# A change to a kernel

A Trainium2 kernel in raw Bass. Each change is traced through the code before it is run; then its result is given, and at the end why.

## The inputs

The reference program's inputs, by name, type and shape:

~~~text
x: float32 [1, 1024, 128]
ctx_768: float32 [1, 6404, 96]
L0_attn_ln1_w: float32 [4, 128]
L0_attn_conv_w: float32 [4, 128, 4]
L0_attn_conv_b: float32 [4, 128]
L0_attn_wi: float32 [4, 4, 32, 32]
L0_attn_wf: float32 [4, 4, 32, 32]
L0_attn_wz: float32 [4, 4, 32, 32]
L0_attn_wo: float32 [4, 4, 32, 32]
L0_attn_rker: float32 [4, 4, 32, 4, 32]
L0_attn_cell_b: float32 [4, 4, 4, 32]
L0_attn_gn_w: float32 [4, 128]
L0_attn_ln2_w: float32 [4, 128]
L0_attn_ff_up: float32 [4, 128, 336]
L0_attn_ff_down: float32 [4, 168, 128]
L0_attn_post_w: float32 [128]
L0_xattn_Wq: float32 [128, 1024]
L0_xattn_Wk: float32 [96, 1024]
L0_xattn_Wv: float32 [96, 1024]
L0_xattn_Wo: float32 [1024, 128]
L0_xattn_bo: float32 [128]
L0_ffn_router_w: float32 [8, 128]
L0_ffn_W1: float32 [8, 128, 512]
L0_ffn_b1: float32 [8, 512]
L0_ffn_W2: float32 [8, 512, 128]
L0_ffn_b2: float32 [8, 128]
~~~

## The kernel

This version passes the check below. Parts that the changes do not touch are left out, as marked.

~~~python
from contextlib import ExitStack
import numpy as np
import concourse.bass as bass
from concourse import mybir
ALU = mybir.AluOpType
ACT = mybir.ActivationFunctionType
AX_X = mybir.AxisListType.X
F32 = mybir.dt.float32
U32 = mybir.dt.uint32
F16 = mybir.dt.float16
BF16 = mybir.dt.bfloat16
P = 128
# ... lines 13 to 16 left out
G_SCALE = H_SCALE * R_SCALE
# ... lines 18 to 22 left out
T_SCALE = 2.0 ** 10
# ... lines 24 to 29 left out
class Attention:
    N = 512
    HEADS_A_UNIT = 4
    GROUP, GROUPS_KEPT = 4, 3
    C_SCALE = 2.0 ** 4
    QK_SCALE = 2.0 ** 8
    S_SCALE = C_SCALE * QK_SCALE
    M_ONE = 2.0 ** 10
    LN_PROB = 10 * LN2
    def __init__(self, nc, ctx, ctx_inside, dims, blocks_inside):
        self.nc = nc
        S, D, HEADS, DHEAD, NK, DC = dims
        self.S, self.D, self.HEADS, self.DHEAD, self.NK, self.DC = dims
# ... lines 43 to 46 left out
        self.KEYS = [(i, min(i + 512, NK)) for i in range(0, NK, 512)]
        self.MX = self.HEADS_A_UNIT * len(self.KEYS)
        self.UNITS_A_BLOCK = HEADS // self.HEADS_A_UNIT
# ... lines 50 to 54 left out
        self.identa = sb("identa", [P, P])
        self.wo_sb = sb("wo_sb", [DHEAD, HEADS, D])
        self.wq_d = sb("wq_d", [P, HEADS, 2 * DHEAD])
        self.post_w = sb("post_w", [P, D])
        self.ln_prob = sb("ln_prob", [P, 1])
        self.mx = sb("mx", [P, self.HEADS_A_UNIT, len(self.KEYS)])
        self.mxn = sb("mxn", [P, self.HEADS_A_UNIT])
        self.rden = sb("rden", [P, self.HEADS_A_UNIT])
        self.y_unit = sb("y_unit", [P, blocks_inside * U4 + 1, D])
        self.keys_h = sb_inside("keys_h", [DC + 1, KT * P], F16)
        self.vals = sb_inside("vals", [P, KT, DC + 1])
        self.vo_w = sb_inside("vo_w", [DC, HEADS, D])
        self.qk_w = sb_inside("qk_w", [P, HEADS, DC])
        self.pick_den = sb_inside("pick_den", [DC + 1, 1])
        self.qh = sb_inside("qh", [DC + 1, U4, N], F16)
        self.qd_in = sb_inside("qd_in", [P, U4, N], F16)
        self.q2_in = sb_inside("q2_in", [DHEAD + 1, U4, N], F16)
# ... lines 72 to 75 left out
        self.xat = sb_inside("xat", [P, P])
# ... lines 77 to 81 left out
        self.o_sb = sb_inside("o_sb", [DC + 1, N])
    def only_in_plain_chunks(self, ctx):
        D, HEADS, DHEAD, DC, KT = self.D, self.HEADS, self.DHEAD, self.DC, self.KT
# ... lines 85 to 102 left out
def pe_scores(pe, at, bank, j, unit, kept, k):
    first = j % at.GROUP * P
    for i in range(at.HEADS_A_UNIT):
        cols = slice(i * P, (i + 1) * P)
        pe.matmul(bank[0:k, cols], at.kc_in[:, kept, i, first:first + k], at.qd_in[:, unit, cols], start=(i == 0), stop=False,
                  skip_group_check=True)
        mm = pe.matmul(bank[0:k, cols], at.k2_in[:, kept, i, first:first + k], at.q2_in[:, unit, cols], start=False,
                       stop=True, skip_group_check=True)
    return mm
def pe_max_score(pe, at, bank, unit, n):
    i, c = divmod(n, len(at.KEYS))
    a0, a1 = at.KEYS[c]
    return pe.matmul(bank[:, 0:a1 - a0], at.qh[0:at.DC, unit, i * P:(i + 1) * P], at.keys_h[0:at.DC, a0:a1],
                     start=True, stop=True)
def dve_max(at, bank, n):
# ... lines 118 to 129 stand in the diff
    return mm
def pe_project(pe, at, bank, unit):
    for i in range(at.HEADS_A_UNIT):
# ... lines 133 to 149 stand in the diff
    for i in range(at.HEADS_A_UNIT):
        head = bank[:, i * P:(i + 1) * P]
        if i == 0:
            v.tensor_scalar(y, head, at.rden[:, 0:1], None, ALU.mult).then_inc(y_step, 1)
        else:
            dve.wait_ge(y_step, done + i)
            v.scalar_tensor_tensor(out=y, in0=head, scalar=at.rden[:, i:i + 1], in1=y,
                                   op0=ALU.mult, op1=ALU.add).then_inc(y_step if i < at.HEADS_A_UNIT - 1 else bank_read, 1)
def dve_block(dve, at, step, k, d_blk, a_st, a_mv, a_rs, a_nm, a_pw, a_xa, d_xa=None):
# ... lines 159 to 165 left out
    if step in (0, 7):
        v.bn_stats(at.sta[:, :], (at.xa if step else at.xs)[:, :]).then_inc(a_st, 1)
    if step in (1, 8):
        dve.wait_ge(a_st, 2 * k + (1 if step == 1 else 2))
        v.bn_aggr(at.mva[:, :], at.sta[:, :]).then_inc(a_mv, 1)
    if step in (4, 11):
# ... lines 172 to 183 left out
    pool.wait_ge(a_mv, n)
    at.nc.gpsimd.tensor_scalar(at.vra[:, :], at.mva[:, 1:2], 1.0, EPS, ALU.mult, ALU.add).then_inc(a_ve, 1)
    pool.wait_ge(a_ve, n)
    at.nc.gpsimd.tensor_tensor(at.rsa[:, :], at.vra[:, :], at.neg_half[:, :], ALU.pow).then_inc(a_rs, 1)
# ... lines 188 to 193 stand in the diff
        start = [2 * chunk_steps + period * u for u in range(units + 2)]
        assert start[units] <= steps
        self.units = units
# ... lines 197 to 216 stand in the diff
        self.maxes = {}
        for v in range(units):
            window = range(max(asked[v] + 2, start[v] - period - 3), start[v] - 4)
            room = [max(0.02, self.ROOM - vector_load[s % chunk_steps] - special.get(s, 0.0)) for s in window]
            total, so_far, n = sum(room), 0.0, 0
# ... lines 222 to 230 stand in the diff
            self.uses[key] = (bank, count[bank])
            free[bank] = read_at
# ... lines 233 to 248 stand in the diff
        self.group_of = {(u, i): u * groups + i // at.GROUP for u in range(units) for i in range(at.KT)}
        last_tile = {g: s for s, tile in self.scores.items() for g in (self.group_of[tile],)}
        tiles_done = {self.group_of[tile]: tile[0] * at.KT + tile[1] + 1 for tile in sorted(self.group_of)}
        self.groups = units * groups
        self.group_load = {}
        for g in range(self.groups):
            s = last_tile[g - at.GROUPS_KEPT] + 1 if g >= at.GROUPS_KEPT else 0
            if s % chunk_steps in self.T_NO_LOAD:
                s += self.T_NO_LOAD.stop - s % chunk_steps
            self.group_load.setdefault(s, []).append((g, tiles_done[g - at.GROUPS_KEPT] if g >= at.GROUPS_KEPT else 0))
        self.block_step = {}
        for s, b in self.block.items():
            for after, step in ((0, 0), (1, 1), (3, 4), (4, 5), (5, 6), (6, 7), (6, 8), (8, 11)):
                self.block_step.setdefault(s + after, []).append((b, step))
        self.scale = {s + 1: (b, 1) for s, b in self.block.items()}
        self.scale.update({s + 6: (b, 2) for s, b in self.block.items()})
        ends = {b: s + 12 for s, b in self.block.items()}
        self.load = {max(4 * b, -(-ends.get(b - 1, 0) // chunk_steps)): b for b in ends}
        self.store = {ends[b] // chunk_steps: b for b in ends}
# ... lines 268 to 274 stand in the diff
        assert len(steps) <= len(places) and chunks * self.SCALE_TILES >= at.KT
        self.at_step = {s: (what, i // 3) for i, (s, what) in enumerate(zip(places, steps))}
        self.scale = {c * chunk_steps + self.T_SCALE: (c * self.SCALE_TILES, min((c + 1) * self.SCALE_TILES, at.KT))
                      for c in range(chunks) if c * self.SCALE_TILES < at.KT}
        self.query = {c * chunk_steps + self.T_QUERY: (2 * c, 2 * c + 2) for c in range(at.HEADS // 2)}
class ByHead:
    PLACES = (0, 1, 2, 4, 7, 8, 11, 12, 13, 14, 15, 16, 18, 19, 20, 21, 23, 25, 27, 28, 31)
    T_STORE = 18
    TILES_A_STORE = 4
    def __init__(self, at, chunks, chunk_steps):
        self.chunk_steps = chunk_steps
        self.keys = [(pair, a0, min(a0 + 512, at.KT * P)) for pair in range(at.HEADS // 2) for a0 in range(0, at.KT * P, 512)]
        self.values = [(j0 // self.TILES_A_STORE, half, j, j == min(j0 + self.TILES_A_STORE, at.KT) - 1)
                       for j0 in range(0, at.KT, self.TILES_A_STORE) for half in range(2)
                       for j in range(j0, min(j0 + self.TILES_A_STORE, at.KT))]
        self.n_keys, self.total = len(self.keys), len(self.keys) + len(self.values)
        self.v_stores = 2 * -(-at.KT // self.TILES_A_STORE)
        places = [c * chunk_steps + p for c in range(chunks) for p in self.PLACES]
# ... lines 293 to 297 left out
def slstm_stage(nc, x, w, ctx_in, wa, scratch_in, scratch_out, dims, at, first_row, xa_out, keys_out, values_out, ones_out):
    S, D, L, H, K, UP = dims
    DH = D // H
    CH = P // L
# ... lines 302 to 309 left out
    T_BIAS, T_RENEW, T_SHIFT = 13, (17, 19, 21, 22, 26, 27), 28
# ... lines 311 to 314 left out
    with ExitStack() as ctx:
# ... lines 316 to 320 left out
        def sem(name):
            s = ctx.enter_context(nc.semaphore(name))
            sems.append(s)
            return s
# ... lines 325 to 392 left out
        with ExitStack() as c2:
# ... lines 394 to 406 left out
            TG = [c2.enter_context(nc.psum_tensor(f"TG{i}", [P, 4, P], F32)) for i in range(2)]
# ... lines 408 to 428 left out
            with nc.Block() as block:
# ... lines 430 to 486 left out
                def _(a):
                    s = nc.scalar
                    full = (KT - 1) * P
# ... lines 490 to 506 left out
                    for j in range(0, KT, 4):
                        n = min(4, KT - j)
                        a.wait_ge(k_t, j // 4 + 1)
                        s.activation(at.keys_h[0:at.DC, j * P:(j + n) * P], KP[j // 4 % 4][0:at.DC, 0:n * P], ACT.Copy,
                                     scale=at.C_SCALE).then_inc(k_hi0, 1)
# ... lines 512 to 517 left out
                def _(pe):
                    pe.wait_ge(z_diag, 1)
                    pe.wait_ge(z_sel, 1)
                    for l in range(L):
                        if l >= 2:
                            pe.wait_ge(z_ev, l - 1)
                        for g in range(4):
                            last = pe.transpose(TG[l % 2][:, g, :], nat[:, l, g, :], ident[:, :])
# ... lines 526 to 624 left out
        MB = [ps(f"MB{i}", [P, 512]) for i in range(2)]
# ... lines 626 to 630 left out
        h_ready, h_high, parts_ready, k_ready, s_ready = (
            sem(n) for n in ("h_ready", "h_high", "parts_ready", "k_ready", "s_ready"))
        B = {n: sem(n) for n in (
            "st1 mv1 ve1 rs1 nb1 nm1 tp1 xn1 cvr sgt xcr xap xbp "
# ... lines 635 to 642 stand in the diff
        d_blk, d_xa = sem("d_blk"), sem("d_xa")
        w_turn, w_turned, w_qk, w_vo, w_kept = (
            sem(n) for n in ("w_turn", "w_turned", "w_qk", "w_vo", "w_kept"))
# ... lines 646 to 652 stand in the diff
            return ap.unsqueeze(2).broadcast_to([*ap.shape, n])
        def by_layer(ap):
            return ap.rearrange("p (l t) -> p l t", l=L)
        def keep_at(parts, c):
            return keep[parts, bass.ds(c, 1), :].rearrange("p a c -> p (a c)")
        def norm_scale(pool, var, n, scale, eps, var_ready, ve_done, rs_done, k):
            pool.wait_ge(var_ready, k)
            nc.gpsimd.tensor_scalar(vare[:, 0:n], var, scale, eps, ALU.mult, ALU.add).then_inc(ve_done, 1)
# ... lines 661 to 675 left out
        def act_norm(a, src, n, k):
            a.wait_ge(B[f"nb{n}"], k)
            nc.scalar.activation(normed[:, :], src, ACT.Identity, bias=nbias[:, 0:1],
                                 scale=rstd[:, 0:1]).then_inc(B[f"nm{n}"], 1)
# ... lines 680 to 683 left out
        def act_xn(a, k):
            a.wait_ge(B["xn1"], 2 * k - 1)
            a.wait_ge(B["tp1"], k)
            nc.scalar.activation(xn[:, :, K - 1:K - 1 + CH], by_layer(TP[:, 0:P]), ACT.Copy).then_inc(B["xn1"], 1)
        def act_gate_xn(a, pair, k):
            rows = slice(pair * 2 * Q, (pair + 1) * 2 * Q)
            nc.scalar.activation(gx[pair][2 * Q:P, :, :], by_layer(TP[rows, 0:P]), ACT.Copy).then_inc(B["xbp" if pair else "xap"], 1)
        def dve_conv(dve, half, k):
            v = nc.vector
            done = 8 * (k - 1)
            def tap(j):
                return v.tensor_tensor(ca[j][:, :, :], xn[:, :, j:j + CH], bc(conv_w[:, :, j], CH), ALU.mult)
            if half == 0:
# ... lines 697 to 700 left out
                dve.wait_ge(B["cvr"], done + 2)
# ... lines 702 to 768 left out
        def dve_gelu(dve, part, k):
            v = nc.vector
            done = 7 * (k - 1)
# ... lines 772 to 844 left out
        def value_parts(by_head, i):
            group, half, j, _ = by_head.values[i - by_head.n_keys]
# ... lines 847 to 850 left out
        def chunks(base, count, plan=None, by_head=None, weights=None):
            with nc.Block() as block:
                @block.sync
                def _(sp):
                    def store(i):
# ... lines 856 to 861 left out
                        elif by_head.values[i - by_head.n_keys][3]:
                            group, half, j, _ = by_head.values[i - by_head.n_keys]
# ... lines 864 to 921 left out
                    if plan:
                        sp.wait_ge(d_ones, 16)
# ... lines 924 to 942 left out
                def _(a):
# ... lines 944 to 965 left out
                        if t == T_XB:
                            act_gate_xn(a, 1, k)
                    def unit_early(step):
                        if step - 1 in plan.turn:
# ... lines 970 to 995 stand in the diff
                            rows, tile = at.rows(i), u * KT + i
                            a.wait_ge(s_done, tile + 1)
                            s.activation(pf[0:rows, tile % 2, :], SC[tile % 2][0:rows, :], ACT.Exp, scale=1.0 / at.S_SCALE,
                                         bias=at.ln_prob[0:rows, 0:1]).then_inc(p_done, 1)
                        if step in plan.keep:
                            a.wait_ge(pv_done, (plan.keep[step] + 1) * KT)
                            s.activation(at.o_sb[:, :], OA[0:at.DC + 1, :], ACT.Copy).then_inc(o_kept, 1)
                    for p in range(count):
                        g = G[p % 2]
                        for t in range(CH):
                            n = p * CH + t + 1
                            a.wait_ge(pre_ready, n)
                            s.activation(tf[:, :], g[Q:2 * Q, t, :], ACT.Tanh, scale=1.0 / G_SCALE).then_inc(f_ready, 1)
                            s.activation(ei[:, :], g[0:Q, t, :], ACT.Exp, scale=1.0 / G_SCALE).then_inc(i_and_u, 1)
                            s.activation(tz[:, :], g[2 * Q:3 * Q, t, :], ACT.Tanh, scale=1.0 / G_SCALE).then_inc(z_ready, 1)
                            s.activation(to[:, :], g[3 * Q:P, t, :], ACT.Tanh,
                                         scale=1.0 / G_SCALE).then_inc(o_and_r if t < CH - 1 else o_last, 1)
# ... lines 1013 to 1016 left out
                            s.activation(st[2 * Q:3 * Q, :], hb[p % 2][:, t, :], ACT.Copy).then_inc(parts_ready, 1)
                            if plan:
                                unit_late(p * CH + t)
                            if by_head and n - 1 in by_head.at_step:
                                i = by_head.at_step[n - 1]
                                a.wait_ge(k_full, i + 1)
                                if i < by_head.n_keys:
# ... lines 1024 to 1026 left out
                                    s.activation(k_hl[:, i % 2, 0, 0:a1 - a0], SC[i % 2][:, 0:a1 - a0], ACT.Copy).then_inc(k_hi, 1)
                                else:
                                    done, b, hi, _, product = value_parts(by_head, i)
                                    if done >= 2:
                                        a.wait_ge(d_vals[b], 16 * (done // 2))
                                    s.activation(hi, product, ACT.Copy).then_inc(k_hi, 1)
                            if weights and n - 1 in weights.at_step:
                                what, h = weights.at_step[n - 1]
                                if what == "turn":
                                    a.wait_ge(w_turn, h + 1)
                                    s.activation(at.w_turned[:, h % 2, :], MB[0][0:at.DHEAD, 0:P + 2 * at.DC], ACT.Copy).then_inc(w_turned, 1)
                                elif what == "qk":
                                    a.wait_ge(w_qk, h + 1)
                                    s.activation(at.qk_w[:, h, :], MB[1][:, 0:at.DC], ACT.Copy,
                                                 scale=at.QK_SCALE * float(at.DHEAD) ** -0.5).then_inc(w_kept, 1)
                                else:
                                    a.wait_ge(w_vo, h + 1)
                                    s.activation(at.vo_w[:, h, :], MB[1][0:at.DC, 0:D], ACT.Copy,
                                                 scale=1.0 / at.C_SCALE).then_inc(w_kept, 1)
                            if weights and n - 1 in weights.scale:
                                j0, j1 = weights.scale[n - 1]
                                s.activation(at.vals[:, j0:j1, 0:at.DC], at.vals[:, j0:j1, 0:at.DC], ACT.Copy,
                                             scale=at.C_SCALE)
                            if weights and n - 1 == weights.T_PARTS:
                                s.activation(at.wv_h[:, :], at.wv_sb[:, :], ACT.Copy).then_inc(wv_hi, 1)
# ... lines 1052 to 1058 left out
                def _(pe):
# ... lines 1060 to 1079 left out
                    def tile_scores(step):
                        u, i = plan.scores[step]
                        tile = u * KT + i
                        if tile >= 2:
# ... lines 1084 to 1091 stand in the diff
                        kept = group % at.GROUPS_KEPT
                        if i % at.GROUP == 0:
                            pe.wait_ge(d_group[kept], 48 * (group // at.GROUPS_KEPT + 1))
                        pe_scores(pe, at, SC[tile % 2], i, u % at.UNITS_A_BLOCK, kept, at.rows(i)).then_inc(s_done, 1)
                    def tile_values(step):
                        u, i = plan.values[step]
                        rows, tile = at.rows(i), u * KT + i
                        pe.wait_ge(p_done, tile + 1)
                        if i == 0 and u:
                            pe.wait_ge(o_kept, u)
                        pe.matmul(OA[0:at.DC + 1, :], at.vals[0:rows, i, :], pf[0:rows, tile % 2, :], start=(i == 0),
                                  stop=(i == KT - 1)).then_inc(pv_done, 1)
                    def bank_for(key):
                        bank, n = plan.uses[key]
                        if n:
                            pe.wait_ge(mb_read[bank], n)
# ... lines 1108 to 1143 stand in the diff
                    for p in range(count):
                        g = G[p % 2]
                        for t in range(CH):
                            n = p * CH + t
# ... lines 1148 to 1155 left out
                            if plan and n in plan.values:
# ... lines 1157 to 1160 left out
                            if by_head and n in by_head.at_step:
# ... lines 1162 to 1164 left out
                                if i < by_head.n_keys:
                                    pair, a0, a1 = by_head.keys[i]
                                    cols = slice(pair * P, (pair + 1) * P)
# ... lines 1168 to 1172 left out
                                else:
                                    if i == by_head.n_keys:
                                        pe.wait_ge(wv_low, 1)
                                    _, half, j, _ = by_head.values[i - by_head.n_keys]
                                    rows, cols = slice(j * P, (j + 1) * P), slice(half * 512, (half + 1) * 512)
# ... lines 1178 to 1182 left out
                            if weights and n in weights.at_step:
                                what, h = weights.at_step[n]
                                cols = slice(h * at.DHEAD, (h + 1) * at.DHEAD)
# ... lines 1186 to 1203 left out
                def _(dve):
# ... lines 1205 to 1229 left out
                            dve_conv(dve, t - T_XN, k)
                        if t == T_SILU:
                            dve_silu(dve, k)
                        dve_renew(t, base + p + 1, k)
# ... lines 1234 to 1264 stand in the diff
                            v.tensor_scalar(nlo[:, :], cn[:, 1, :], N_LOW, None, ALU.max).then_inc(k_ready, 1)
                        if t == T_RENEW[1]:
                            dve.wait_ge(k_ready, m + 1)
                            v.tensor_scalar(pw[:, :].bitcast(U32), nlo[:, :].bitcast(U32), 0x7F800000, None,
# ... lines 1269 to 1271 left out
                        if t == T_RENEW[2]:
                            dve.wait_ge(k_ready, m + 3)
                            v.tensor_scalar(kd[:, :], ke[:, :], -1.0, float(CH + 127), ALU.mult, ALU.add).then_inc(k_ready, 1)
                            v.reciprocal(nlo[:, :], pw[:, :]).then_inc(k_ready, 1)
                        if t == T_RENEW[3]:
                            dve.wait_ge(k_ready, m + 5)
                            v.tensor_tensor(ks[:, :], kap[:, :], kd[:, :], ALU.add).then_inc(k_ready, 1)
                            v.tensor_tensor(rck[:, :], nlo[:, :], keep_at(slice(0, Q), c), ALU.mult).then_inc(k_ready, 1)
                        if t in T_RENEW[4:]:
                            half = T_RENEW.index(t) - 4
# ... lines 1282 to 1287 left out
                            else:
                                ins.then_inc(k_ready, 1)
                                v.tensor_tensor(kap[:, :], ks[:, :], keep_at(slice(0, Q), c), ALU.mult).then_inc(k_ready, 1)
                    for p in range(count):
                        now = hb[p % 2]
                        for t in range(CH):
# ... lines 1294 to 1303 left out
                            v.reciprocal(rn[:, :], cn[:, 1, :]).then_inc(o_and_r, 1)
# ... lines 1305 to 1397 left out
class Experts:
    def __init__(self, nc, ctx, dims):
        S, D, E, FF = dims
# ... lines 1401 to 1419 left out
def attention_tail(nc, at, ex, ctx_sem, x, scratch_out, first_row, xa_in, first_block, keys_by_head, values_by_head, ones_in, w_ffn, bo):
    S, D, DC, KT, N, MX, UNITS, TILES = at.S, at.D, at.DC, at.KT, at.N, at.MX, at.UNITS_A_BLOCK, at.TILES
    DHEAD, HEADS, NB = at.DHEAD, at.HEADS, TILES - first_block
# ... lines 1423 to 1430 left out
    with ExitStack() as ctx:
# ... lines 1432 to 1435 left out
        def sem(name):
            return ctx_sem.enter_context(nc.semaphore(name))
# ... lines 1438 to 1461 left out
        MB = [ps(f"MT{i}", [P, 512]) for i in range(2)]
        OA = [ps(f"OT{i}", [P, 512]) for i in range(2)]
        XP = ps("XP", [P, 512])
        s_done, p_done, h_dve, l_dve, l_pool, pv_done, o_free = (
            sem(n) for n in ("s_done", "p_done", "h_dve", "l_dve", "l_pool", "pv_done", "o_free"))
        m_done, m_max, m_col, xp_full, xp_read, q_hi, r_den, y_step, y_sum, o_lo, k_one = (
# ... lines 1468 to 1476 left out
        uses = ["turn", ("q", 0), ("q", 1), ("row", 0)]
# ... lines 1478 to 1484 left out
        def spread(j):
            def upto(i):
# ... lines 1487 to 1503 left out
        with nc.Block() as block:
# ... lines 1505 to 1584 left out
            def _(pe):
# ... lines 1586 to 1588 left out
                def queries(h):
                    turn_bank(("q", h))
                    pe.matmul(XP[:, :], at.wq_d[:, h, :], xt[:, :], start=True, stop=True).then_inc(xp_full, 1)
                def maxes(h, ns):
                    for n in ns:
                        done = h * MX + n
# ... lines 1595 to 1603 left out
                def row(h):
# ... lines 1605 to 1610 left out
                def scores(t):
                    g, j = divmod(t, KT)
                    k = at.rows(j)
                    keys = slice(j * P, j * P + k)
# ... lines 1615 to 1643 left out
                for t in range(TOTAL):
# ... lines 1645 to 1674 left out
                    else:
                        pe.wait_ge(p_done, t + 1)
# ... lines 1677 to 1699 left out
            def _(dve):
# ... lines 1701 to 1713 left out
                def queries(h):
                    dve.wait_ge(xp_full, use[("q", h)] + 1)
                    v.tensor_copy(qd[:, h % NK_, :], XP[:, :]).then_inc(q_hi, 1)
                    dve.wait_ge(q_hi, h + 1)
                    v.tensor_tensor(q2[0:DHEAD, h % NK_, :], XP[0:DHEAD, :], qd[0:DHEAD, h % NK_, :],
                                    ALU.subtract).then_inc(xp_read, 1)
                def maxes(h, ns):
                    for n in ns:
                        done = h * MX + n
                        dve.wait_ge(m_done, done + 1)
# ... lines 1724 to 1730 stand in the diff
                                    ALU.mult).then_inc(xp_read, 1)
                def keep_sums(g):
                    dve.wait_ge(pv_done, KT * (g + 1))
# ... lines 1734 to 1741 left out
                def flipped(g):
                    v.reciprocal(at.rden[:, :], o_low[:, :, 0]).then_inc(r_den, 1)
                    dve.wait_ge(xp_full, use[("flip", g)] + 1)
                    v.tensor_copy(o_t[:, :], XP[0:DHEAD, :]).then_inc(xp_read, 1)
                def out(g):
                    dve.wait_ge(r_den, g + 1)
                    dve.wait_ge(xp_full, use[("out", g)] + 1)
                    if g:
                        dve.wait_ge(y_step, (NB - 1) * g)
# ... lines 1751 to 1753 left out
                    for i in range(NB):
                        y, part = y_all[:, first_block + i, :], XP[:, i * P:(i + 1) * P]
                        v.scalar_tensor_tensor(out=y, in0=part, scalar=at.rden[:, i:i + 1], in1=y,
                                               op0=ALU.mult, op1=ALU.add).then_inc(y_step if i < NB - 1 else xp_read, 1)
# ... lines 1758 to 1768 left out
                dve.wait_ge(xp_full, use["turn"] + 1)
# ... lines 1770 to 1775 left out
                for t in range(TOTAL):
                    g, j = divmod(t, KT)
                    k1 = at.rows((t + 1) % KT)
                    if t + 1 < TOTAL and hi_by_vector(t + 1):
                        dve.wait_ge(p_done, t + 2)
# ... lines 1781 to 1839 left out
def experts_stage(nc, ex, identa, w, out, cap):
    S, D, E, FF, TILES, FC = ex.S, ex.D, ex.E, ex.FF, ex.TILES, ex.FC
# ... lines 1842 to 1853 left out
    with ExitStack() as ctx:
        def sb(name, shape, dt=F32):
            return ctx.enter_context(nc.sbuf_tensor(name, shape, dt))
        def sem(name):
            return ctx.enter_context(nc.semaphore(name))
# ... lines 1859 to 1902 left out
        bank = [ctx.enter_context(nc.psum_tensor(f"EB{i}", [P, 512], F32)) for i in range(8)]
# ... lines 1904 to 1927 left out
        def cols(e):
# ... lines 1929 to 1931 left out
        with nc.Block() as block:
# ... lines 1933 to 1970 left out
            def _(a):
# ... lines 1972 to 2014 left out
                done = 0
# ... lines 2016 to 2025 left out
            def _(pe):
# ... lines 2027 to 2051 left out
                def turn(b):
# ... lines 2053 to 2270 left out
def decoder_kernel(nc, t, out):
    _, S, D = t["x"].shape
    NK, DC = t["ctx_768"].shape[1:]
    L, H, DH, _ = t["L0_attn_wi"].shape
    K = t["L0_attn_conv_w"].shape[2]
    UP = t["L0_attn_ff_down"].shape[1]
    E, _, FF = t["L0_ffn_W1"].shape
    DHEAD = 64
# ... lines 2279 to 2313 left out
~~~

## The check

Each version is built for the chip and then run in the instruction-level simulator with its race detector on. The run must end, and the outputs must be finite and agree with the reference within bounds. A version can fail by a data race, a semaphore race, a deadlock, NaN or inf, wrong values, a read of memory that it has not written, or a refusal by the build. The simulator fills memory that was never written with NaN and refuses most reads of bytes that still belong to an earlier tile. The race detector takes semaphore waits and drains, with what follows from them, as order. Queue order serves between TensorE's matmuls and transposes, except in the row-tile case below; on another engine it does not order a compute instruction's write after an earlier compute instruction's read, whatever the distance. It also counts as data races, when nothing orders them, two engines on one PSUM bank and 32-partition quadrant, reads included; two matmuls from different row tiles of one tiling mode into one bank and quadrant; and two Pool instructions in which different Q7 cores both read or both write the same 16 partitions, the cores being counted from each operand's start partition. A wait on an engine's compute instruction covers its earlier compute instructions. Most reads of SBUF or PSUM bytes last written under another tensor's name are refused, padding included.

## Change 1, to the kernel above

~~~diff
--- before.py
+++ after.py
@@ -118,12 +118,10 @@
     i, c = divmod(n, len(at.KEYS))
     a0, a1 = at.KEYS[c]
     return at.nc.vector.tensor_reduce(at.mx[:, i, c:c + 1], bank[:, 0:a1 - a0], AX_X, ALU.max)
-def dve_max_column(at):
-    return at.nc.vector.tensor_reduce(at.mxn[:, :], at.mx[:, :, :], AX_X, ALU.max)
-def pe_max_row(pe, at, bank):
-    for i in range(at.HEADS_A_UNIT):
-        mm = pe.matmul(bank[at.DHEAD:at.DHEAD + 1, i * P:(i + 1) * P], at.mxn[:, i:i + 1], at.identa[:, :], start=True, stop=True)
-    return mm
+def dve_max_column(at, i):
+    return at.nc.vector.tensor_reduce(at.mxn[:, i:i + 1], at.mx[:, i, :], AX_X, ALU.max)
+def pe_max_row(pe, at, bank, i):
+    return pe.matmul(bank[at.DHEAD:at.DHEAD + 1, 0:P], at.mxn[:, i:i + 1], at.identa[:, :], start=True, stop=True)
 def pe_den(pe, at, bank):
     for i in range(at.HEADS_A_UNIT):
         mm = pe.matmul(bank[:, i:i + 1], at.o_sb[:, i * P:(i + 1) * P], at.pick_den[:, :], start=True, stop=True)
@@ -133,17 +131,17 @@
         mm = pe.matmul(bank[:, i * P:(i + 1) * P], at.o_sb[0:at.DC, i * P:(i + 1) * P],
                        at.vo_w[:, unit * at.HEADS_A_UNIT + i, :], start=True, stop=True)
     return mm
-def pe_queries(pe, at, bank, unit):
-    for i in range(at.HEADS_A_UNIT):
-        mm = pe.matmul(bank[0:at.DC, i * P:(i + 1) * P], at.qk_w[:, unit * at.HEADS_A_UNIT + i, :], at.xat[:, :],
-                       start=True, stop=True)
-    return mm
-def pe_head_queries(pe, at, bank, unit):
-    for i in range(at.HEADS_A_UNIT):
-        mm = pe.matmul(bank[:, i * P:(i + 1) * P], at.wq_d[:, unit * at.HEADS_A_UNIT + i, :], at.xat[:, :], start=True, stop=True)
-    return mm
-def dve_q_low(at, bank, unit):
-    return at.nc.vector.tensor_tensor(at.q2_in[0:at.DHEAD, unit, :], bank[0:at.DHEAD, :], at.qd_in[0:at.DHEAD, unit, :],
+def pe_out(pe, at, bank, unit, i):
+    cols = slice(i * P, (i + 1) * P)
+    pe.matmul(bank[:, P:P + 1], at.o_sb[:, cols], at.pick_den[:, :], start=True, stop=True)
+    return pe.matmul(bank[:, 0:P], at.o_sb[0:at.DC, cols], at.vo_w[:, unit * at.HEADS_A_UNIT + i, :], start=True, stop=True)
+def pe_queries(pe, at, bank, unit, i):
+    return pe.matmul(bank[0:at.DC, 0:P], at.qk_w[:, unit * at.HEADS_A_UNIT + i, :], at.xat[:, :], start=True, stop=True)
+def pe_head_queries(pe, at, bank, unit, i):
+    return pe.matmul(bank[:, 0:P], at.wq_d[:, unit * at.HEADS_A_UNIT + i, :], at.xat[:, :], start=True, stop=True)
+def dve_q_low(at, bank, unit, i):
+    cols = slice(i * P, (i + 1) * P)
+    return at.nc.vector.tensor_tensor(at.q2_in[0:at.DHEAD, unit, cols], bank[0:at.DHEAD, 0:P], at.qd_in[0:at.DHEAD, unit, cols],
                                       ALU.subtract)
 def dve_heads_out(dve, at, bank, y, y_step, done, bank_read):
     v = at.nc.vector
@@ -188,6 +186,8 @@
 class Timetable:
     ROOM = 1.15
     T_NO_LOAD = range(15, 20)
+    FOR_QUERIES = (0, 1, 2, 3, 5, 6, 7, 11, 12, 15, 18, 19, 20)
+    FOR_OUT = (1, 2, 4, 7, 8, 14, 15, 18, 21, 27, 31)
     MAX_COST = 0.667
     def __init__(self, at, blocks, steps, chunk_steps, vector_load):
         period, units = at.KT + 1, blocks * at.UNITS_A_BLOCK
@@ -197,20 +197,45 @@
         self.scores = {start[u] + i: (u, i) for u in range(units) for i in range(at.KT)}
         self.values = {s + 1: tile for s, tile in self.scores.items()}
         self.keep = {start[u] + at.KT: u for u in range(units)}
-        self.out = {start[u] + period: u for u in range(units - 1)}
         self.block = {24: 0}
         self.block.update({start[at.UNITS_A_BLOCK * b - 2] - 13: b for b in range(1, blocks)})
         self.turn = {s + 9: b for s, b in self.block.items()}
-        self.queries = {35: 0, 46: 1}
-        self.queries.update({start[v - 2] - 1: v for v in range(2, units)})
-        self.head_queries = {s + 3: v for s, v in self.queries.items()}
-        self.column = {start[v] - 4: v for v in range(units)}
-        self.row = {start[v] - 3: v for v in range(units)}
-        asked = {v: s for s, v in self.queries.items()}
-        special = {s: 1.3 for s in self.out}
-        special.update({s: 0.6 for s in self.column})
+        H = range(at.HEADS_A_UNIT)
+        taken = set(self.turn)
+        def next_free(places, s):
+            while s % chunk_steps not in places or s in taken:
+                s += 1
+            taken.add(s)
+            return s
+        self.queries, self.head_queries, self.out, self.column, self.row = {}, {}, {}, {}, {}
+        asked = {}
+        asked[0] = 34
+        for i in H:
+            self.queries[next_free(range(chunk_steps), 34 + i)] = 0, i
+        for i in H:
+            self.head_queries[next_free(range(chunk_steps), 40 + 5 * i)] = 0, i
+        for i in H:
+            s = next_free(self.FOR_QUERIES, start[0] + 1 + i)
+            self.queries[s] = 1, i
+            asked.setdefault(1, s)
+        for i in H:
+            self.head_queries[next_free(range(chunk_steps), start[0] + 22 + 5 * i)] = 1, i
+        for u in range(units):
+            for i in H:
+                if u:
+                    self.out[next_free(self.FOR_OUT, start[u] + 2 + 10 * i)] = u - 1, i
+            if u + 2 < units:
+                for i in H:
+                    s = next_free(self.FOR_QUERIES, start[u] + 1 + 4 * i)
+                    self.queries[s] = u + 2, i
+                    asked.setdefault(u + 2, s)
+                for i in H:
+                    s = next_free(self.FOR_QUERIES, start[u] + 17 + 5 * i)
+                    assert s < start[u + 1] - 5
+                    self.head_queries[s] = u + 2, i
+        special = {s + 1: 0.55 for s in self.out}
         for s in self.head_queries:
-            special[s + 2] = special.get(s + 2, 0.0) + 0.7
+            special[s + 1] = special.get(s + 1, 0.0) + 0.25
         for s in self.block:
             for i in range(9):
                 special[s + i] = special.get(s + i, 0.0) + 0.35
@@ -222,9 +247,24 @@
             for s, r in zip(window, room):
                 so_far += r
                 upto = at.MX if s == window[-1] else min(at.MX, int(so_far / total * at.MX + 0.5))
+                if s != window[-1]:
+                    upto = min(upto, n + (1 if s in taken else 4))
                 if upto > n:
                     self.maxes.setdefault(s, []).extend((v, i) for i in range(n, upto))
                 n = upto
+            for i in H:
+                last = max(s for s in window if (v, (i + 1) * len(at.KEYS) - 1) in self.maxes.get(s, ()))
+                self.column[last + 1] = v, i
+                s = last + 2
+                while s in taken or len(self.maxes.get(s, ())) > 1:
+                    s += 1
+                assert s < start[v] - 1
+                taken.add(s)
+                self.row[s] = v, i
+            assert n == at.MX
+        for tile in self.queries.values():
+            asked_at = next(s for s, key in self.queries.items() if key == tile)
+            assert asked_at < min(s for s, keys in self.maxes.items() if (tile[0], tile[1] * len(at.KEYS)) in keys)
         self.uses, free, count = {}, [-1.0, -1.0], [0, 0]
         def take(key, read_at):
             bank = 0 if free[0] <= free[1] else 1
@@ -233,16 +273,15 @@
             count[bank] += 1
         for s in range(steps):
             if s in self.out:
-                take(("den", self.out[s]), s + 0.5)
-                take(("out", self.out[s]), s + 0.6)
+                take(("out",) + self.out[s], s + 1.7)
             if s in self.turn:
                 take(("turn", self.turn[s]), s + 1.3)
             if s in self.queries:
-                take(("queries", self.queries[s]), s + 2.3)
+                take(("queries",) + self.queries[s], s + 1.3)
             if s in self.head_queries:
-                take(("head queries", self.head_queries[s]), s + 2.5)
+                take(("head queries",) + self.head_queries[s], s + 1.7)
             if s in self.row:
-                take(("row", self.row[s]), s + 1.3)
+                take(("row",) + self.row[s], s + 1.3)
             for i, key in enumerate(self.maxes.get(s, ())):
                 take(("max",) + key, s + 0.7 + 0.01 * i)
         groups = -(-at.KT // at.GROUP)
@@ -268,7 +307,7 @@
         assert len(self.load) == len(self.store) == len(ends)
 class WeightsByHead:
     PLACES = (3, 5, 6, 24, 26)
-    T_SCALE, SCALE_TILES, T_QUERY, T_PARTS = 16, 6, 27, 26
+    T_SCALE, SCALE_TILES, T_QUERY, T_PARTS = 9, 6, 29, 30
     def __init__(self, at, chunks, chunk_steps):
         steps = [("turn", "qk", "vo")[i % 3] for i in range(3 * at.HEADS)]
         places = [c * chunk_steps + p for c in range(chunks) for p in self.PLACES]
@@ -635,8 +674,8 @@
             "yt ysum yc ysq yvar gve grs yrr gnw x1r st2 mv2 ve2 rs2 nb2 nm2 tp2 n2r upr gsr gqr thr glr acr tpa atr dnr x2r"
         ).split()}
         d_xin, d_out = sem("d_xin"), sem("d_out")
-        s_done, p_done, pv_done, o_kept, m_col, q_hi, y_step = (
-            sem(n) for n in ("s_done", "p_done", "pv_done", "o_kept", "m_col", "q_hi", "y_step"))
+        s_done, p_done, pv_done, o_kept, m_col, y_step = (
+            sem(n) for n in ("s_done", "p_done", "pv_done", "o_kept", "m_col", "y_step"))
         mb_full, mb_read = [[sem(f"{n}{i}") for i in range(2)] for n in ("mb_full", "mb_read")]
         a_st, a_mv, a_ve, a_rs, a_nm, a_pw, a_xa = (
             sem(n) for n in ("a_st", "a_mv", "a_ve", "a_rs", "a_nm", "a_pw", "a_xa"))
@@ -646,7 +685,7 @@
         wv_hi, wv_low = sem("wv_hi"), sem("wv_low")
         d_vals = [sem(f"d_vals{i}") for i in range(2)]
         d_group = [sem(f"d_group{i}") for i in range(at.GROUPS_KEPT)]
-        d_ones, hq_hi = sem("d_ones"), sem("hq_hi")
+        d_ones, hq_hi, den_ready = sem("d_ones"), sem("hq_hi"), sem("den_ready")
         k_full, k_hi, k_low = sem("k_full"), sem("k_hi"), sem("k_low")
         d_keys = [sem(f"d_keys{i}") for i in range(2)]
         def bc(ap, n):
@@ -970,26 +1009,24 @@
                             bank, n = plan.uses["turn", plan.turn[step - 1]]
                             a.wait_ge(mb_full[bank], n + 1)
                             s.activation(at.xat[:, :], MB[bank][:, 0:P], ACT.Copy).then_inc(mb_read[bank], 1)
-                        for half in range(2):
-                            if step - 1 - half in plan.queries:
-                                v = plan.queries[step - 1 - half]
-                                bank, n = plan.uses["queries", v]
-                                cols = slice(half * 2 * P, (half + 1) * 2 * P)
-                                a.wait_ge(mb_full[bank], n + 1)
-                                s.activation(at.qh[0:at.DC, v % at.UNITS_A_BLOCK, cols], MB[bank][0:at.DC, cols],
-                                             ACT.Copy).then_inc(mb_read[bank] if half else q_hi, 1)
-                            if step - 1 - half in plan.head_queries:
-                                v = plan.head_queries[step - 1 - half]
-                                bank, n = plan.uses["head queries", v]
-                                cols = slice(half * 2 * P, (half + 1) * 2 * P)
-                                a.wait_ge(mb_full[bank], n + 1)
-                                s.activation(at.qd_in[:, v % at.UNITS_A_BLOCK, cols], MB[bank][:, cols], ACT.Copy).then_inc(hq_hi, 1)
+                        if step - 1 in plan.queries:
+                            v, i = plan.queries[step - 1]
+                            bank, n = plan.uses["queries", v, i]
+                            a.wait_ge(mb_full[bank], n + 1)
+                            s.activation(at.qh[0:at.DC, v % at.UNITS_A_BLOCK, i * P:(i + 1) * P], MB[bank][0:at.DC, 0:P],
+                                         ACT.Copy).then_inc(mb_read[bank], 1)
+                        if step - 1 in plan.head_queries:
+                            v, i = plan.head_queries[step - 1]
+                            bank, n = plan.uses["head queries", v, i]
+                            a.wait_ge(mb_full[bank], n + 1)
+                            s.activation(at.qd_in[:, v % at.UNITS_A_BLOCK, i * P:(i + 1) * P], MB[bank][:, 0:P],
+                                         ACT.Copy).then_inc(hq_hi, 1)
                         if step - 1 in plan.row:
-                            v = plan.row[step - 1]
-                            bank, n = plan.uses["row", v]
+                            v, i = plan.row[step - 1]
+                            bank, n = plan.uses["row", v, i]
                             a.wait_ge(mb_full[bank], n + 1)
-                            s.activation(at.q2_in[at.DHEAD:at.DHEAD + 1, v % at.UNITS_A_BLOCK, :],
-                                         MB[bank][at.DHEAD:at.DHEAD + 1, :], ACT.Copy, scale=-1.0 / at.M_ONE).then_inc(mb_read[bank], 1)
+                            s.activation(at.q2_in[at.DHEAD:at.DHEAD + 1, v % at.UNITS_A_BLOCK, i * P:(i + 1) * P],
+                                         MB[bank][at.DHEAD:at.DHEAD + 1, 0:P], ACT.Copy, scale=-1.0 / at.M_ONE).then_inc(mb_read[bank], 1)
                     def unit_late(step):
                         if step in plan.scores:
                             u, i = plan.scores[step]
@@ -1084,8 +1121,9 @@
                             pe.wait_ge(p_done, tile - 1)
                         if i == 0:
                             for kind in ("head queries", "row"):
-                                bank, n = plan.uses[kind, u]
-                                pe.wait_ge(mb_read[bank], n + 1)
+                                for head in range(at.HEADS_A_UNIT):
+                                    bank, n = plan.uses[kind, u, head]
+                                    pe.wait_ge(mb_read[bank], n + 1)
                             if u == 0:
                                 pe.wait_ge(d_ones, 16)
                         group = plan.group_of[u, i]
@@ -1108,36 +1146,34 @@
                         return MB[bank], mb_full[bank]
                     def bank_work(step):
                         if step in plan.out:
-                            u = plan.out[step]
+                            u, i = plan.out[step]
                             pe.wait_ge(o_kept, u + 1)
-                            bank, full = bank_for(("den", u))
-                            pe_den(pe, at, bank).then_inc(full, 1)
-                            bank, full = bank_for(("out", u))
-                            pe_project(pe, at, bank, u % at.UNITS_A_BLOCK).then_inc(full, 1)
+                            bank, full = bank_for(("out", u, i))
+                            pe_out(pe, at, bank, u % at.UNITS_A_BLOCK, i).then_inc(full, 1)
                         if step in plan.turn:
                             b = plan.turn[step]
                             bank, full = bank_for(("turn", b))
                             pe.wait_ge(a_nm, 2 * b + 2)
                             pe.transpose(bank[:, 0:P], at.xn_a[:, :], at.identa[:, :]).then_inc(full, 1)
                         if step in plan.queries:
-                            v = plan.queries[step]
-                            if v % at.UNITS_A_BLOCK == 0:
+                            v, i = plan.queries[step]
+                            if v % at.UNITS_A_BLOCK == 0 and i == 0:
                                 turn_bank, n = plan.uses["turn", v // at.UNITS_A_BLOCK]
                                 pe.wait_ge(mb_read[turn_bank], n + 1)
-                            bank, full = bank_for(("queries", v))
-                            pe_queries(pe, at, bank, v % at.UNITS_A_BLOCK).then_inc(full, 1)
+                            bank, full = bank_for(("queries", v, i))
+                            pe_queries(pe, at, bank, v % at.UNITS_A_BLOCK, i).then_inc(full, 1)
                         if step in plan.head_queries:
-                            v = plan.head_queries[step]
-                            bank, full = bank_for(("head queries", v))
-                            pe_head_queries(pe, at, bank, v % at.UNITS_A_BLOCK).then_inc(full, 1)
+                            v, i = plan.head_queries[step]
+                            bank, full = bank_for(("head queries", v, i))
+                            pe_head_queries(pe, at, bank, v % at.UNITS_A_BLOCK, i).then_inc(full, 1)
                         if step in plan.row:
-                            v = plan.row[step]
-                            pe.wait_ge(m_col, v + 1)
-                            bank, full = bank_for(("row", v))
-                            pe_max_row(pe, at, bank).then_inc(full, 1)
+                            v, i = plan.row[step]
+                            pe.wait_ge(m_col, at.HEADS_A_UNIT * v + i + 1)
+                            bank, full = bank_for(("row", v, i))
+                            pe_max_row(pe, at, bank, i).then_inc(full, 1)
                         for v, i in plan.maxes.get(step, ()):
-                            if i == 0:
-                                query_bank, n = plan.uses["queries", v]
+                            if i % len(at.KEYS) == 0:
+                                query_bank, n = plan.uses["queries", v, i // len(at.KEYS)]
                                 pe.wait_ge(mb_read[query_bank], n + 1)
                             bank, full = bank_for(("max", v, i))
                             pe_max_score(pe, at, bank, v % at.UNITS_A_BLOCK, i).then_inc(full, 1)
@@ -1234,31 +1270,38 @@
                     def unit_work(step):
                         for b, block_step in plan.block_step.get(step, ()):
                             dve_block(dve, at, block_step, b, d_blk, a_st, a_mv, a_rs, a_nm, a_pw, a_xa, d_xa)
-                        if step in plan.out:
-                            u = plan.out[step]
-                            bank, n = plan.uses["den", u]
+                        if step - 1 in plan.out:
+                            u, i = plan.out[step - 1]
+                            done = at.HEADS_A_UNIT * u + i
+                            bank, n = plan.uses["out", u, i]
                             dve.wait_ge(mb_full[bank], n + 1)
-                            v.reciprocal(at.rden[:, :], MB[bank][:, 0:at.HEADS_A_UNIT]).then_inc(mb_read[bank], 1)
-                            dve.wait_ge(mb_read[bank], n + 1)
-                            bank, n = plan.uses["out", u]
-                            dve.wait_ge(mb_full[bank], n + 1)
-                            dve_heads_out(dve, at, MB[bank], at.y_unit[:, u + 1, :], y_step, (at.HEADS_A_UNIT - 1) * u,
-                                          mb_read[bank])
-                        if step - 2 in plan.head_queries:
-                            q = plan.head_queries[step - 2]
-                            bank, n = plan.uses["head queries", q]
-                            dve.wait_ge(hq_hi, 2 * (q + 1))
-                            dve_q_low(at, MB[bank], q % at.UNITS_A_BLOCK).then_inc(mb_read[bank], 1)
+                            v.reciprocal(at.rden[:, i:i + 1], MB[bank][:, P:P + 1]).then_inc(den_ready, 1)
+                            dve.wait_ge(den_ready, done + 1)
+                            y, head = at.y_unit[:, u + 1, :], MB[bank][:, 0:P]
+                            if i == 0:
+                                v.tensor_scalar(y, head, at.rden[:, 0:1], None, ALU.mult).then_inc(mb_read[bank], 1)
+                            else:
+                                last_bank, last = plan.uses["out", u, i - 1]
+                                dve.wait_ge(mb_read[last_bank], last + 1)
+                                v.scalar_tensor_tensor(out=y, in0=head, scalar=at.rden[:, i:i + 1], in1=y,
+                                                       op0=ALU.mult, op1=ALU.add).then_inc(mb_read[bank], 1)
+                        if step - 1 in plan.head_queries:
+                            q, i = plan.head_queries[step - 1]
+                            bank, n = plan.uses["head queries", q, i]
+                            dve.wait_ge(hq_hi, at.HEADS_A_UNIT * q + i + 1)
+                            dve_q_low(at, MB[bank], q % at.UNITS_A_BLOCK, i).then_inc(mb_read[bank], 1)
                         for u, i in plan.maxes.get(step, ()):
                             bank, n = plan.uses["max", u, i]
                             dve.wait_ge(mb_full[bank], n + 1)
                             dve_max(at, MB[bank], i).then_inc(mb_read[bank], 1)
                         if step in plan.column:
-                            u = plan.column[step]
+                            u, head = plan.column[step]
                             for bank in range(2):
-                                n = max(n for (kind, *key), (b, n) in plan.uses.items() if kind == "max" and key[0] == u and b == bank)
-                                dve.wait_ge(mb_read[bank], n + 1)
-                            dve_max_column(at).then_inc(m_col, 1)
+                                n = max((n for (kind, *key), (b, n) in plan.uses.items()
+                                         if kind == "max" and key[0] == u and key[1] // len(at.KEYS) == head and b == bank), default=-1)
+                                if n >= 0:
+                                    dve.wait_ge(mb_read[bank], n + 1)
+                            dve_max_column(at, head).then_inc(m_col, 1)
                     def dve_renew(t, c, k):
                         m = 9 * (k - 1)
                         if t == T_RENEW[0]:
@@ -1724,7 +1767,7 @@
                         dve_max(at, MB[done % 2], n).then_inc(m_max, 1)
                 def column(h):
                     dve.wait_ge(m_max, (h + 1) * MX)
-                    dve_max_column(at).then_inc(m_col, 1)
+                    v.tensor_reduce(at.mxn[:, :], at.mx[:, :, :], AX_X, ALU.max).then_inc(m_col, 1)
                 def row(h):
                     dve.wait_ge(xp_full, use[("row", h)] + 1)
                     v.tensor_scalar(q2[DHEAD:DHEAD + 1, h % NK_, :], XP[DHEAD:DHEAD + 1, :], -1.0 / at.M_ONE, None,
~~~

### Trace

1. Hunks, in order.
 - Helpers: `dve_max_column`, `pe_max_row`, `pe_queries`, `pe_head_queries`, `dve_q_low` become per head. New `pe_out` writes a denominator in column P and a head in columns 0:P of one MB bank.
 - `Timetable`: `FOR_QUERIES`, `FOR_OUT`, `next_free`; dictionaries now hold `(unit, head)`.
 - Max placement, per-head columns and rows, new asserts.
 - `take` keys and read times.
 - `WeightsByHead`: `T_SCALE` 16→9, `T_QUERY` 27→29, `T_PARTS` 26→30.
 - Semaphores: `q_hi` removed, `den_ready` added.
 - ACT: per-head copies into `qh`, `qd_in`, `q2_in`.
 - PE: per-head waits and matmuls.
 - DVE: per-head out, q-low, column.
 - Tail: column reduce written inline.

2. `pe_out`. Can the second `start=True` harm the first matmul? The Trainium skill's PSUM page says `first_mm` clears bits, not data, over the bank. Both matmuls are complete groups and nothing accumulates afterwards. The value in column P survives. Their columns are disjoint.

3. DVE out. `v.reciprocal(at.rden[:, i:i + 1], ...)` increments `den_ready`, then the wait for `done + 1` precedes its use as a scalar. For u=0, i=0..3 the waits are 1..4; u=1 starts at 5. For i>0, `dve.wait_ge(mb_read[last_bank], last + 1)` orders the read of `y` after the previous write. A rewrite of rden column 3 in the next unit follows waits on that unit's earlier outputs, which cover the old read. Ordered.

4. mx and mxn reuse. `column` waits `mb_read` for the last max of that head on each bank, and `default=-1` skips an unused bank. Row matmul (v,i) waits `m_col >= 4v+i+1`. Columns run head by head and unit by unit, so the count agrees. A later max on DVE waits `mb_full` from a PE matmul issued after the rows of the older unit, which closes write-after-read.

5. xat reuse. Turn b is at `start[4b-2] - 4`, taking four units a block. The last head query of block b-1 belongs to unit 4b-1, placed in loop u=4b-3 with `assert s < start[u + 1] - 5`. It precedes the turn in PE order, and ACT waits the turn's `mb_full`. Closed.

6. Bank counters. Each use increments `mb_read[bank]` once: ACT for turn, queries and row, DVE for head queries, out and max. The next use waits on it in `bank_for`. Plan order within a step (out, turn, queries, head queries, row, maxes) equals `bank_work` order. No mismatch.

7. `hq_hi`. ACT increments once for each head query in step order: `MB[bank][:, 0:P], ACT.Copy).then_inc(hq_hi, 1)`. DVE waits `dve.wait_ge(hq_hi, at.HEADS_A_UNIT * q + i + 1)`. This needs head queries to occur in order of (q, i). Does the timetable place them so?

 Take chunk_steps 32, which the existing places up to 31 and `P // L` suggest; start[0] = 64. The result below depends only on offsets inside the chunk beginning at start[0].
 - Unit 0 head queries: 40, 45, 50, 55. Queries hold 34..37, the first turn holds 33, so these steps are free. After them `hq_hi` = 4.
 - Unit 1 queries from 65: offsets 1, 2, 3, then 4 is not a place, so 5: steps 65, 66, 67, 69.
 - Unit 1 head queries: `start[0] + 22 + 5 * i` gives 86, 91, 96, 101, all free.
 - Loop u=0 places nothing in out. Unit 2 queries start at 65, 69, 73, 77: they land on 70, 71, 75, 79 (offsets 6, 7, 11, 15).
 - Unit 2 head 0: starts at `start[0] + 17` = 81. Offset 17 is not in `FOR_QUERIES`; offset 18 is. Step 82 is free, since rows are placed later and the later turns lie near start[2] and beyond.
 - Unit 2 head 1: starts at 86; the next allowed offset is 0 of the next chunk, 96, which is taken, so 97.

 So (2,0) at step 82 precedes (1,0) at step 86. Other offsets cannot rescue it: start[0]+18 is below start[0]+22 for any chunk length containing those places.

8. Following it. At step 82 PE issues head query (2,0). At step 83 ACT copies it, and `hq_hi` goes 4→5. At step 83 DVE enters `if step - 1 in plan.head_queries` with q=2, i=0 and waits for 4*2+0+1 = 9. The missing four increments come from the copies of (1,0), (1,1), (1,2) and (2,1), at ACT steps 87, 92, 97 and 98.

9. Can ACT reach those steps while DVE stands at step 83? ACT waits `pre_ready` at each step and copies `hb[p % 2][:, t, :]`; DVE's step has `now = hb[p % 2]` and `v.reciprocal(rn[:, :], cn[:, 1, :]).then_inc(o_and_r, 1)`, the recurrence itself. The exact waits around hb are left out, but independently of them `unit_work` maxes also release `mb_read` banks that PE needs: PE stops at `bank_for` once both MB banks await DVE, and bank (2,0) itself is released only by the stalled `dve_q_low`. With one bank held, the next max on the other bank needs DVE for its release, so PE cannot get to step 86 either. Unit 1's max window opens near step 67 and runs to start[1]-5, so maxes do fall between. The Trainium skill states VectorE's queue is strict FIFO, so no later DVE work passes the wait.

10. Would the old count have matched? Formerly one head query per unit came in unit order, two copies each, and `2 * (q + 1)` held. Unit 2 exists: at least one block of several units is planned and the `u + 2 < units` branch runs. Nothing printed adds increments to `hq_hi`.

11. Remaining places. Score waits name `mb_read` for all four heads. The last unit's output still seems to use `dve_heads_out`; its lines and any use of `y_step` are left out. The `WeightsByHead` moves shift steps only; the waits behind `T_SCALE` are not printed. The tail's inline reduce equals the old helper.

12. Weighing. Buffers, banks and per-head dependences close. The single count that disagrees is `hq_hi`: a wait for 9 when 5 is the most that can arrive before DVE moves on, on every schedule. The forecast is that DVE, ACT and PE wait on each other around step 83 and the run does not end.

Verdict before the run: it deadlocks (chance of passing: 4 in 100).

### Result

The version deadlocked.

~~~text
DeadlockException: Deadlock detected!
simulate(): machine quiescent with 76 timeline(s) still parked — deadlock:
  core 0 I-18079: parked on SemWait { wait: SyncWait { sync_type: semaphore, id: 186, ant_name: Some("s_done"), wait_mode: sem_ge_imm, wait_value: Some(24), wait_reg: None }, receive_overhead_ns: 0 }
  core 0 I-19062: parked on SemWait { wait: SyncWait { sync_type: semaphore, id: 144, ant_name: Some("mv1"), wait_mode: sem_ge_imm, wait_value: Some(3), wait_reg: None }, receive_overhead_ns: 35 }
  core 0 I-20278: parked on SemWait { wait: SyncWait { sync_type: semaphore, id: 138, ant_name: Some("h_ready"), wait_mode: sem_ge_imm, wait_value: Some(85), wait_reg: None }, receive_overhead_ns: 8 }
[cut]
~~~

## Trying a fix

Step 8 of the trace found it: DVE asks `hq_hi` for 9 at step 83, where 5 is possible. The `h_ready` wait for 85 fits a recurrence stopped there; `s_done` 24 names tile 23, likely queued ahead. The wait needs the copy's rank in time; `m_col` and `den_ready` keep unit order.

~~~diff
--- before.py
+++ after.py
@@ -1289,5 +1289,5 @@
                             q, i = plan.head_queries[step - 1]
                             bank, n = plan.uses["head queries", q, i]
-                            dve.wait_ge(hq_hi, at.HEADS_A_UNIT * q + i + 1)
+                            dve.wait_ge(hq_hi, sum(s < step for s in plan.head_queries))
                             dve_q_low(at, MB[bank], q % at.UNITS_A_BLOCK, i).then_inc(mb_read[bank], 1)
                         for u, i in plan.maxes.get(step, ()):
~~~

At DVE step s the sum counts every head query placed at s-1 or earlier, which is exactly the number of copies ACT has made through its own step s. Unit 2 head 0 then waits for 5, and later increments follow from the same ACT queue. The timetable and the bank order stay. The main risk is the left-out output of the last unit, which may expect `y_step` counts that the earlier units no longer give. Chance of passing: 66 in 100.

The patched version passed the check.

The run bears out that the count asked of `hq_hi` was the fault: only that count differs, and the patched version passes (it was not run on a chip). The patch cures the fault: each wait covers its own copy and the timetable stays. The risk named for `y_step` did not show in the check. The readings of `h_ready` and `s_done` 24 guessed at left-out lines, and the pass does not prove them.

## Why change 1 failed

The deciding rule is that a wait on a shared count must follow the order of the increments. It comes from the code. Before the change each unit had one head-query entry, the entries came in unit order, and a formula in the unit number was therefore also a rank.

A chip would hang too (not run): the Trainium skill's page on hangs lists unsatisfiable semaphore waits as a cause, and VectorE's queue is strict FIFO.

The trace in hindsight. The forecast was right. Steps 7 and 8 decided it, and both hold when recounted.

Step 4's "issued after the rows of the older unit" was not proved for every head: a row may stand at `start[v]` - 2, while the next unit's maxes may open at `start[v]` - 3. Step 5 rested on four units a block, and the step numbers of steps 7 and 8 on 32 steps a chunk, neither of them printed; that (2,0) comes before (1,0) does not rest on the chunk length. Step 9 set aside left-out hb waits, and step 11 the last unit's output and the `T_SCALE` waits. The patched version touches none of these and passes, so they do not fail the check.

To carry over. When a change splits a unit's work into pieces placed by a slot search, list the pieces in time order and check that every wait on a shared counter asks for the rank in that order. An index formula serves only where it gives that rank, as it does for `m_col` and `den_ready`.
